# A change to a kernel

A Trainium2 kernel in raw Bass. Each change is traced through the code before it is run; then its result is given, and at the end why.

## The inputs

From the reference program:

~~~python
kernel_name = 'mk_gnn_ffn_d1_gnn_r8_481e9d'
~~~

The reference program's inputs, by name, type and shape:

~~~text
x: float32 [12500, 256]
src: int32 [200000]
dst: int32 [200000]
edge_weight: float32 [200000]
L0_gnn_W1: float32 [256, 256]
L0_gnn_b1: float32 [256]
L0_gnn_W2: float32 [256, 256]
L0_gnn_b2: float32 [256]
L0_ffn_W1: float32 [256, 1024]
L0_ffn_b1: float32 [1024]
L0_ffn_Wg: float32 [1024, 8]
L0_ffn_bg: float32 [8]
L0_ffn_Wd: float32 [8, 1024, 256]
L0_ffn_bd: float32 [8, 256]
~~~

## The kernel

This version passes the check below. Parts that the changes do not touch are left out, as marked.

~~~python
import concourse.bass as bass
from concourse import mybir
from contextlib import ExitStack
P = 128
def bass_gnn_then_routed_ffn(
    nc: bass.Bass,
    x: bass.AP,
    src: bass.AP,
    dst: bass.AP,
    edge_weight: bass.AP,
    gnn_W1: bass.AP,
    gnn_b1: bass.AP,
    gnn_W2: bass.AP,
    gnn_b2: bass.AP,
    ffn_W1: bass.AP,
    ffn_b1: bass.AP,
    ffn_Wg: bass.AP,
    ffn_bg: bass.AP,
    ffn_Wd: bass.AP,
    ffn_bd: bass.AP,
    out: bass.AP,
):
    f32, i32, i16 = mybir.dt.float32, mybir.dt.int32, mybir.dt.int16
    ALU, ACT, AX = mybir.AluOpType, mybir.ActivationFunctionType, mybir.AxisListType
    N, C = x.shape
    E = dst.shape[0]
    HID = ffn_W1.shape[1]
    NX = ffn_Wg.shape[1]
    KC = C // P
    KH = HID // P
    T = 4
    GE = T * P
    W = 96
    SLOTS = 8
    HALF = SLOTS // 2
    ITERS = -(-E // (GE * SLOTS))
    NG = ITERS * SLOTS
    NH = NG // HALF
    NB = -(-N // P)
    LAST = N - (NB - 1) * P
    NPAD = NB * P
    LEAD = 3
    DEPTH = 5
    AGG = NPAD + W
    GCH = -(-NG // P)
    AHEAD = 4
    TBL = NG + AHEAD * HALF
    FULL_ROWS = E // GE
    LAST_EDGES = E - FULL_ROWS * GE
    BODY = (GCH - 1) * P
    TAILG = NG - BODY
    NT = NB + NX - 1
    QB = 4
    RING = 2 * QB
    LB = 7
    LV = 5
    PAY = HID + C
    FAR = float(NT * P)
    PG = P + NX
    PERB = 512 // PG
    FUSED = 2 * PERB
    EPS = 1e-5
    PACK = 14
    KWIN = (N - 1) // W
    LNT = 7
    LNR = LNT * P
    LNC = NB // LNT
    RAWI = LNC // 2 + 1
    LNSHORT = LNC * LNR - N
    assert NH - 1 + LEAD >= NB
    assert SLOTS == 2 * HALF and HALF == 4 and NB < 256 and NPAD < (1 << PACK)
    assert NB % (2 * LB) == 0 and C + (KH - FUSED) * P <= 512 and 0 < TAILG <= 32 and FULL_ROWS > BODY
    assert NB == LNC * LNT and LNC == 2 * (RAWI - 1) and RAWI % 2 == 0 and LNC == 14 and NT % RING == 1 and NH < P
    assert ITERS % 2 == 1 and ITERS > RAWI + 2
    xn_d = nc.dram_tensor("xn_scratch", [N, C], f32, kind="Internal").ap()
    h1_d = nc.dram_tensor("h1_scratch", [NPAD, C], f32, kind="Internal").ap()
    pay_d = nc.dram_tensor("pay_scratch", [NPAD, PAY], f32, kind="Internal").ap()
    ctx = ExitStack()
    with ctx:
        def sb(name, shape, dt=f32):
            return ctx.enter_context(nc.sbuf_tensor(name, shape, dt))
        def ps(name, shape):
            return ctx.enter_context(nc.psum_tensor(name, shape, f32))
        def sem(name):
            return ctx.enter_context(nc.semaphore(name))
# ... lines 86 to 91 left out
        S = sb("S", [P, HALF, T, W])
# ... lines 93 to 104 left out
        ident = sb("ident", [P, P])
# ... lines 106 to 109 left out
        stage = sb("stage", [P, KC, P])
# ... lines 111 to 113 left out
        HT = work[:, 0:HID].rearrange("p (k n) -> p k n", k=KH)
# ... lines 115 to 126 left out
        LG = sb("LG", [P, NB + DEPTH + 1, NX])
        lgflat = LG[:, :, :].rearrange("p b e -> p (b e)")
        lg0 = 0
        def of_logits(*shape):
            nonlocal lg0
            n = 1
            for d in shape:
                n *= d
            lg0 += n
            assert lg0 <= (NB + DEPTH + 1) * NX
            return lgflat[:, lg0 - n:lg0]
# ... lines 138 to 142 left out
        xstd, xrstd, xnmr = (of_logits(LNT) for _ in range(3))
        epsc = sb("epsc", [P, 1])
        prefer = sb("prefer", [P, NX])
        iota_p = sb("iota_p", [P, P])
        iota_w, tnum = iota_p[:, 0:W], iota_p[:, 0:NT]
        node = sb("node", [P, NB])
        lists = sb("lists", [P, 2, NT])
        ids = sb("ids", [P, RING], i32)
        etab = sb("etab", [1, NT], i32)
        flat = aggT[:, :, :].rearrange("p k n -> p (k n)")
        RW = GCH * GE
        def table(n, dt=f32):
            v = flat[:, n * RW:(n + 1) * RW]
            return (v if dt is f32 else v.bitcast(dt)).rearrange("p (c e) -> p c e", c=GCH)
        rdst_i, rsrc_i, rwgt, rdst, rsrc, rrel = table(0, i32), table(1, i32), table(2), table(3), table(4), table(5)
        def gvec(n, dt=f32):
            v = flat[:, 6 * RW + n * GCH:6 * RW + (n + 1) * GCH]
            return v if dt is f32 else v.bitcast(dt)
        def grow(n, dt=f32):
            v = work[0:1, n * GCH * P:(n + 1) * GCH * P]
            return v if dt is f32 else v.bitcast(dt)
        rflat = rows[:, :, :, :].rearrange("p s t c -> p (s t c)")
        def gate(n):
            return rflat[:, n * NB * NX:(n + 1) * NB * NX].rearrange("p (b e) -> p b e", e=NX)
        def per_node(n):
            return rflat[:, 7 * NB * NX + n * NB:7 * NB * NX + (n + 1) * NB]
        wdk = flat[:, 0:NX * KH * C].rearrange("p (k xc) -> p k xc", k=KH)
# ... lines 170 to 172 left out
        obuf = flat[:, o2:o2 + QB * C].rearrange("p (b c) -> p b c", b=QB)
        payx = flat[:, o2 + QB * C:o2 + QB * C + QB * PAY].rearrange("p (b f) -> p b f", b=QB)
        o3 = o2 + QB * C
        lane_is = flat[:, o3:o3 + 2 * LB * P].rearrange("p (s b n) -> p s b n", s=2, b=LB)
        o4 = o3 + 2 * LB * P
        in_tile = work[:, 0:2 * LB * NT].rearrange("p (s b n) -> p s b n", s=2, b=LB)
        tile_is = flat[:, o4:o4 + 4 * LB * NT].rearrange("p (s b v n) -> p s b v n", s=2, b=LB, v=2)
        HTx = work[:, 0:2 * HID].rearrange("p (b k n) -> p b k n", b=2, k=KH)
        assert max(o3 + QB * PAY, o4 + 4 * LB * NT) <= KC * AGG and 6 * RW + 8 * GCH <= KC * AGG
        assert 8 * GCH * P <= 16 * C and 7 * NB * NX + 16 * NB <= SLOTS * T * C
        pA = ps("pA", [P, 2, 512])
        pZ = ps("pZ", [P, 512])
        pT = ps("pT", [P, 512])
        pB = ps("pB", [P, 1024])
        pC = ps("pC", [P, 1024])
        pOV = pZ[:, C:C + KC * W]
        pROW = (pC[0:1, 0:NG], pT[0:1, 0:NG])
        pL = pT[:, 0:2 * NT]
        pF = pC[:, :].rearrange("p (b n) -> p b n", b=2)[:, :, 0:PERB * PG].rearrange("p b (c g) -> p b c g", g=PG)
        pLG = pZ[:, C + KC * W:C + KC * W + NX]
        def group_sum(u):
            at = u % 2 * C
            return pA[:, u // 2, at:at + KC * W]
        block = ctx.enter_context(nc.Block())
        s_held = {e.engine: sem(f"held_{n}") for n, e in
                  (("sync", nc.sync), ("pool", nc.gpsimd), ("dve", nc.vector), ("act", nc.scalar))}
        s_const = sem("constants_ready")
        NCONST = 10
# ... lines 201 to 264 left out
        s_gate = sem("dve_gate_step")
        s_dlog = sem("logits_less_max_ready")
        s_gexp = sem("gate_exp_ready")
        s_oh = sem("choice_ready")
        s_rank = sem("ranks_ready")
        s_in = sem("in_tile_ready")
        s_tile = sem("place_matrices_ready")
        s_tgate = sem("gate_matrices_ready")
        s_lmm = sem("list_products_done")
        s_wd = sem("expert_weights_loaded")
        s_et = sem("dve_expert_table_step")
        s_etr = sem("expert_table_ready")
        s_ids = sem("ids_staged")
        s_pg = [sem(f"payload_gathered_{i}") for i in range(QB)]
        s_eT = sem("expert_tile_transposed")
# ... lines 280 to 282 left out
        s_yb = sem("expert_output_biased")
        s_o = sem("output_tile_ready")
        s_out = [sem(f"output_scattered_{i}") for i in range(QB)]
        def need(eng, semaphore, value):
            if isinstance(value, int) and value < 1:
                return
            eng.wait_ge(semaphore, value)
        def hold(eng, semaphore, value):
            if isinstance(value, int) and value < 1:
                return
            eng.wait_ge(semaphore, value)
            if not isinstance(value, int):
                eng.sem_inc(s_held[eng.engine], 1)
        class Steps:
            def __init__(self, eng, semaphore):
                self.eng, self.sem, self.base, self.n = eng, semaphore, 0, 0
            def then(self, ins, own=False):
                self.n += 1
                ins.then_inc(self.sem, 1)
                (hold if own else need)(self.eng, self.sem, self.base + self.n)
        def within(value, low, high):
            return nc.s_assert_within(value, low, high, skip_runtime_bounds_check_because=
                                      "windows end at the group's largest dst, which is below the number of nodes")
        def runs(eng, count):
            yield 0
            with eng.Fori(1, count - 1) as i:
                yield i
            yield count - 1
        def block_of(j):
            return bass.ds(j * -P + (NB - 1) * P, P)
        def flows(k, j):
            return not isinstance(j, int) or j - k < NB
        def half_flags(eng, layer, h):
            v = eng.value_load(regs[0:1, bass.ds(h, 1), 0 if layer else 3], min_val=0, max_val=(1 << 17) - 1)
            return v >> 16, (v >> 8) & 255, v & 255
        def overflow_windows(eng, g):
            ws = eng.value_load(wins[0:1, bass.ds(g, 1), 0], min_val=0, max_val=NG * P)
            we = eng.value_load(wins[0:1, bass.ds(g, 1), 1], min_val=0, max_val=NG * P)
            return ws, we
        def ticks(eng, start, end, tick):
            with eng.If(start < end):
                with eng.Fori(start, end) as j:
                    tick(nc.s_assert_within(j, 0, NB - 1, skip_runtime_bounds_check_because=
                                            "the table's last end is the number of blocks"))
        @block.sync
        def _(sp):
            tables = ((rsrc_i, src, s_rows[0]), (rdst_i, dst, s_rows[1]), (rwgt, edge_weight, s_rows[2]))
            def body(to, frm, done):
                sp.dma_start(to[:, 0:GCH - 1, :],
                             frm[0:BODY * GE].rearrange("(c p e) -> p c e", p=P, e=GE)).then_inc(done, 16)
            def tail(to, frm, done):
                sp.dma_start(to[0:FULL_ROWS - BODY, GCH - 1, :],
                             frm[BODY * GE:FULL_ROWS * GE].rearrange("(p e) -> p e", e=GE)).then_inc(done, 16)
                sp.dma_start(to[FULL_ROWS - BODY:FULL_ROWS - BODY + 1, GCH - 1, 0:LAST_EDGES],
                             frm[FULL_ROWS * GE:E].rearrange("(a e) -> a e", a=1)).then_inc(done, 16)
# ... lines 338 to 364 left out
            def load_x(j):
                if isinstance(j, int) and j == 0:
                    sp.dma_start(xb[0:LAST, :], x[(NB - 1) * P:N, :]).then_inc(s_xb, 16)
                else:
                    sp.dma_start(xb, x[block_of(j), :]).then_inc(s_xb, 16)
            load_x(0)
            def blocks_io(j, load=None, x1_rows=True, hidden_rows=True):
                if x1_rows or load is not None:
                    sp.wait_ge(s_elu[1], j + 2)
                if load is not None:
                    load()
                if x1_rows:
                    sp.dma_start(pay_d[block_of(j - 1), HID:PAY], x1).then_inc(s_x1st, 16)
                    sp.wait_ge(s_x1st, 16 * j)
                sp.sem_inc(s_free[1], 1)
# ... lines 380 to 389 left out
                blocks_io(j, x1_rows=j == NB)
            sp.wait_ge(s_stage[1], NB + 1)
            for k in range(KH):
                sp.dma_start(wdk[:, k, :].rearrange("p (x c) -> p x c", x=NX),
                             ffn_Wd[:, k * P:(k + 1) * P, :].rearrange("x p c -> p x c")).then_inc(s_wd, 16)
            sp.dma_start(bd, ffn_bd.rearrange("x (a c) -> a (x c)", a=1).to_broadcast([P, NX * C])).then_inc(s_wd, 16)
            sp.wait_ge(s_out[0], 16 * (NT // QB + 1))
            for q in range(1, QB):
                sp.wait_ge(s_out[q], 16 * (NT // QB))
        @block.gpsimd
        def _(pool):
            pool.memset(rdst_i[0:TAILG, GCH - 1, :], N - 1).then_inc(s_rows_clear, 1)
            pool.memset(rsrc_i[0:TAILG, GCH - 1, :], 0).then_inc(s_rows_clear, 1)
            pool.memset(rwgt[0:TAILG, GCH - 1, :], 0.0).then_inc(s_rows_clear, 1)
            pool.memset(ones[:, :], 1.0).then_inc(s_const, 1)
            pool.memset(zeros[:, :, :], 0.0).then_inc(s_const, 1)
            pool.wait_ge(s_const, 2)
            pool.affine_select(out=ident[:, :], in_=ones[:, :], compare_op=ALU.is_equal, fill=0.0, base=0,
                               pattern=[[-1, P]], channel_multiplier=1).then_inc(s_const, 1)
# ... lines 409 to 412 left out
            for t in (tdst, twgt, tsrc):
                pool.memset(t[:, :, NG:TBL], 0.0).then_inc(s_tbl_clear, 1)
            for to, pattern, base, per_lane in ((woff, [[W, KWIN + 1]], 0, 0),
                                                (prefer, [[-1, NX]], NX, 0), (iota_p, [[1, P]], 0, 0),
# ... lines 417 to 419 left out
            def gathers(layer, source, i, par, half):
                for u in range(HALF):
                    s = half * HALF + u
                    if u == 0:
                        hold(pool, s_idx[layer], 2 * i + half + 1)
                    hold(pool, s_mm[layer], SLOTS * i + s + 1)
                    for t in range(T):
                        at = idx[:, 2 * par + half, u, t:t + 1]
                        pool.indirect_dma_start(rows[:, s, t, :], None, source,
                                                bass.IndirectOffsetOnAxis(at, 0))\
                            .then_inc(s_gath[layer][s], 16)
            def iteration(layer, source, i, par):
                for half in range(2):
                    gathers(layer, source, i, par, half)
            pool.wait_ge(s_tcopied, 3 * GCH)
            with pool.Fori(0, RAWI // 2) as q:
                for par in range(2):
                    iteration(0, x, 2 * q + par, par)
            gathers(0, x, RAWI, RAWI % 2, 0)
            pool.wait_ge(s_xst, 16 * LNC + 1)
            gathers(0, xn_d, RAWI, RAWI % 2, 1)
            iteration(0, xn_d, RAWI + 1, (RAWI + 1) % 2)
# ... lines 442 to 444 left out
            iteration(0, xn_d, ITERS - 1, (ITERS - 1) % 2)
            pool.wait_ge(s_h1st, 16 * NB)
            with pool.Fori(0, ITERS // 2) as q:
                for par in range(2):
                    iteration(1, h1_d, 2 * q + par, par)
            iteration(1, h1_d, ITERS - 1, (ITERS - 1) % 2)
            pool.wait_ge(s_payst, 16 * NB)
            pool.wait_ge(s_x1st, 16 * NB)
            def gather(t, q, r):
                hold(pool, s_ids, t + 1)
                pool.indirect_dma_start(payx[:, q, :], None, pay_d,
                                        bass.IndirectOffsetOnAxis(ids[:, r:r + 1], 0)).then_inc(s_pg[q], 16)
            def scatter(t, q, r):
                hold(pool, s_o, t + 3)
                pool.indirect_dma_start(out, bass.IndirectOffsetOnAxis(ids[:, r:r + 1], 0), obuf[:, q, :],
                                        None, bounds_check=N - 1, oob_is_err=False).then_inc(s_out[q], 16)
            for q in range(QB):
                gather(q, q, q)
            for i in runs(pool, NT // RING):
                for r in range(RING):
                    t = RING * i + r
                    scatter(t, r % QB, r)
                    if not isinstance(t, int) or t + QB < NT:
                        gather(t + QB, r % QB, (r + QB) % RING)
            scatter(NT - 1, 0, 0)
        @block.scalar
        def _(act):
            def copy_table(n):
                c = n % GCH
                cnt = P if c < GCH - 1 else TAILG
                act.wait_ge(s_tT, n + 1)
                at = NG - c * P - cnt
                act.activation((tsrc, twgt, tdst)[n // GCH][:, :, at:at + cnt],
                               pB[:, (n % 2) * 512:(n % 2 + 1) * 512].rearrange("p (t g) -> p t g", t=T)[:, :, 0:cnt],
                               ACT.Copy).then_inc(s_tcopied, 1)
            act.wait_ge(s_const, 2)
            act.activation(aggT[:, 1, :], zeros[:, 0, 0:1].to_broadcast([P, AGG]), ACT.Copy).then_inc(s_aggclear, 1)
            for n in range(3 * GCH):
                copy_table(n)
            act.wait_ge(s_const, NCONST)
            act.wait_ge(s_grow, 1)
            act.wait_ge(s_tcopied, 3 * GCH)
            act.activation(aggT[:, 0, :], zeros[:, 0, 0:1].to_broadcast([P, AGG]), ACT.Copy).then_inc(s_aggclear, 1)
            act.wait_ge(s_regs, 1)
            def stage_block(layer, j, h):
                act.wait_ge(s_add[layer], HALF * h + HALF)
                hold(act, s_z[layer], j + 1)
                act.activation(stage[:, :, :], aggT[:, :, block_of(j)],
                               ACT.Copy).then_inc(s_stage[layer], 1)
            def exponent(layer, j):
                act.wait_ge(s_zb[layer], j + 2)
                act.wait_ge(s_elu[layer], j + 1)
                act.activation(zneg[:, :], zb[:, :], ACT.Relu, scale=-1.0).then_inc(s_zneg[layer], 1)
                act.wait_ge(s_zneg[layer], j + 1)
                act.activation(zexp[:, :], zneg[:, :], ACT.Exp, scale=-1.0).then_inc(s_zexp[layer], 1)
            def tick1(j, h):
                if flows(0, j):
                    stage_block(0, j, h)
                exponent(0, j)
                if flows(0, j):
                    hold(act, s_stage[0], j + 2)
                    act.activation(aggT[:, :, block_of(j)], zeros[:, :, :], ACT.Copy).then_inc(s_blkclear, 1)
            def tick2(j, h):
                if flows(0, j):
                    stage_block(1, j, h)
                if flows(1, j):
                    exponent(1, j)
                if flows(2, j):
                    act.wait_ge(s_var2, j + 1)
                    act.wait_ge(s_xn2, j + 1)
                    act.activation(bstd[:, 0:1], bmv[:, 1:2], ACT.Sqrt, bias=epsc[:, :]).then_inc(s_std2, 1)
                act.wait_ge(s_hback, j + 2)
                act.wait_ge(s_payfree, j + 1)
                act.activation(payh[:, 0:FUSED * P].rearrange("p (b c n) -> p b c n", b=2, n=P), pF[:, :, :, 0:P],
                               ACT.Copy)
                act.activation(payh[:, FUSED * P:], pT[:, C:C + (KH - FUSED) * P], ACT.Copy).then_inc(s_payc, 1)
                if flows(4, j):
                    act.wait_ge(s_hb, j + 2)
                    act.wait_ge(s_log, j + 2)
                    act.activation(HT, hid, ACT.Gelu).then_inc(s_gelu, 1)
            for sm in (s_stage[0], s_zexp[0], s_stage[1], s_zexp[1], s_std2, s_gelu, s_payc):
                act.sem_inc(sm, 1)
            def chunk_rows(c):
                at = c * LNR - ((c + 3) >> 4) * LNSHORT - ((c + 2) >> 4) * LNR
                return bass.ds(at if isinstance(c, int) else nc.s_assert_within(
                    at, 0, N - LNR, skip_runtime_bounds_check_because="the last chunk ends at the last row"), LNR)
            def load_chunk(c, buf):
                act.dma_start(xc[buf], x[chunk_rows(c), :].rearrange("(p t) f -> p t f", t=LNT)).then_inc(s_xin, 16)
            def row_root(pair, s):
                act.wait_ge(s_var, pair + 1)
                act.activation(std[:, s:s + 2, :], mv[:, s:s + 2, :, 1], ACT.Sqrt, bias=epsc[:, :]).then_inc(s_std, 1)
            def row_normalise(pair, s):
                act.wait_ge(s_nmr, pair + 1)
                for n in range(2):
                    for t in range(T):
                        last = act.activation(rows[:, s + n, t, :], rows[:, s + n, t, :], ACT.Identity,
                                              bias=nmr[:, s + n, t:t + 1], scale=rstd[:, s + n, t:t + 1])
                    last.then_inc(s_na, 1)
            def chunk_root(c):
                act.wait_ge(s_xvar, c + 1)
                act.activation(xstd[:, :], xmv[:, :, 1], ACT.Sqrt, bias=epsc[:, :]).then_inc(s_xstd, 1)
            def chunk_normalise(c, buf):
                act.wait_ge(s_xnmr, c + 1)
                for t in range(LNT):
                    last = act.activation(xc[buf][:, t, :], xc[buf][:, t, :], ACT.Identity,
                                          bias=xnmr[:, t:t + 1], scale=xrstd[:, t:t + 1])
                last.then_inc(s_xna, 1)
            def chunk_store(c, buf):
                hold(act, s_xna, c + 1)
                act.dma_start(xn_d[chunk_rows(c), :].rearrange("(p t) f -> p t f", t=LNT), xc[buf])\
                   .then_inc(s_xst, 16)
# ... lines 556 to 583 left out
            for layer in range(2):
# ... lines 585 to 591 left out
                if layer == 0:
                    tick1(NB, None)
            for j in range(NB, NB + DEPTH):
                tick2(j, None)
            act.wait_ge(s_dlog, 1)
            act.activation(gate(1), gate(0), ACT.Exp).then_inc(s_gexp, 1)
            GATE, NUM = per_node(4), per_node(12)
            for c in range(NB // LB):
                n = c % 2
                need(act, s_lmm, c - 1)
                act.wait_ge(s_in, c + 1)
                for k in range(LB):
                    b = c * LB + k
                    if k >= LV:
                        act.activation(tile_is[:, n, k, 0, :], in_tile[:, n, k, :], ACT.Copy, scale=NUM[:, b:b + 1])
                    last = act.activation(tile_is[:, n, k, 1, :], in_tile[:, n, k, :], ACT.Copy, scale=GATE[:, b:b + 1])
                last.then_inc(s_tgate, 1)
            def copy_half(t, b2):
                act.wait_ge(s_eT, t + 1)
                act.wait_ge(s_y, t + 1)
                act.activation(HTx[:, b2, 0:KH // 2, :],
                               (pB, pC)[b2][:, 0:512].rearrange("p (k n) -> p k n", k=KH // 2),
                               ACT.Copy).then_inc(s_eTa, 1)
            with act.Fori(0, NT // 2) as i:
                for b2 in range(2):
# ... lines 617 to 619 left out
        def _(dve):
# ... lines 621 to 623 left out
            def stage_idx(layer, h, at):
                to = idx[:, bass.ds(at, 1), :, :].rearrange("p a g t -> p (a g) t")
                v.tensor_copy(to, tsrc[:, :, bass.ds(h * HALF, HALF)].rearrange("p t g -> p g t"))\
                 .then_inc(s_idx[layer], 1)
            def tables():
# ... lines 629 to 635 left out
                LO, HI, D, Q = gvec(0), gvec(1), gvec(2), gvec(3)
# ... lines 637 to 660 left out
            dve.wait_ge(s_const, 4)
            v.tensor_copy(identg[:, :, 0:P], ident[:, :].unsqueeze(1).to_broadcast([P, KH, P])).then_inc(s_const, 1)
            dve.wait_ge(s_grow, 1)
            LOr, HIr, NVf, INC, STA = grow(1, i32), grow(0), grow(2), grow(3), grow(4)
# ... lines 665 to 678 left out
            A, B, R = grow(5), grow(6), grow(7, i32)
            FL = grow(2)
            FLX = (grow(1), grow(2))
# ... lines 682 to 704 left out
            for word, ends, to in ((0, A1, 3), (1, A, 0)):
                F = FLX[word]
# ... lines 707 to 722 left out
            def build_S(layer, g, half):
                dve.wait_ge(s_mm[layer], g + (SLOTS - HALF + 1))
                for t in range(T):
                    last = v.tensor_scalar(S[:, half, t, :], iota_w[:, :], tdst[:, t, bass.ds(g, 1)],
                                           twgt[:, t, bass.ds(g, 1)], ALU.is_equal, ALU.mult)
                last.then_inc(s_S[layer], 1)
            def overflow(layer, g, base):
                ws, we = overflow_windows(dve, g)
                with dve.If(ws < we):
                    with dve.Fori(ws, we) as w:
                        k = within(w - ws + 1, 1, KWIN)
                        v.tensor_scalar(cur[:, :], tdst[:, :, bass.ds(g, 1)].rearrange("p t g -> p (t g)"),
                                        woff[:, bass.ds(k, 1)], None, ALU.subtract).then_inc(s_ovc[layer], 1)
                        dve.wait_ge(s_ovc[layer], w + 1)
                        for t in range(T):
# ... lines 738 to 746 left out
            def bases_of(h, u):
                pair = dve.value_load(regs[0:1, bass.ds(h, 1), 1 + u // 2], min_val=0,
                                      max_val=(1 << 2 * PACK) - 1)
                return [nc.s_assert_within(one, 0, N - 1, skip_runtime_bounds_check_because=
                                           "a dst is below the number of nodes")
                        for one in (pair & ((1 << PACK) - 1), pair >> PACK)]
            def wide_groups(layer, h):
                hold(dve, s_add[layer], HALF * h + HALF)
                for u in range(0, HALF, 2):
                    bases = bases_of(h, u)
                    for n in range(2):
                        overflow(layer, HALF * h + u + n, bases[n])
            def pair_ready(layer, h, u):
                bases = bases_of(h, u)
                dve.wait_ge(s_mm[layer], HALF * h + u + 2 + SLOTS)
                return bases
            def edges_group(layer, h, u, base):
                g = HALF * h + u
                hold(dve, s_add[layer], g + HALF)
                to = aggT[:, :, bass.ds(base, W)]
                v.tensor_tensor(to, to, group_sum(u).rearrange("p (k n) -> p k n", k=KC), ALU.add)\
                 .then_inc(s_add[layer], 1)
                build_S(layer, g + HALF, u)
            def row_statistics(pair, s, value):
                for n in range(2):
                    dve.wait_ge(s_gath[0][s + n], value)
                    for t in range(T):
                        last = v.bn_stats(stats[:, s + n, t, :], rows[:, s + n, t, :])
                last.then_inc(s_st, 1)
                hold(dve, s_st, pair + 1)
                for n in range(2):
                    for t in range(T):
                        last = v.bn_aggr(mv[:, s + n, t, :], stats[:, s + n, t, :])
                last.then_inc(s_var, 1)
            def row_scales(pair, s):
                dve.wait_ge(s_std, pair + 1)
                v.reciprocal(rstd[:, s:s + 2, :], std[:, s:s + 2, :]).then_inc(s_rstd, 1)
                dve.wait_ge(s_rstd, pair + 1)
                v.scalar_tensor_tensor(out=nmr[:, s:s + 2, :], in0=mv[:, s:s + 2, :, 0], scalar=-1.0,
                                       in1=rstd[:, s:s + 2, :], op0=ALU.mult, op1=ALU.mult).then_inc(s_nmr, 1)
            def chunk_statistics(c, buf):
                dve.wait_ge(s_xin, 16 * (c + 1))
                for t in range(LNT):
                    last = v.bn_stats(xstats[:, t, :], xc[buf][:, t, :])
                last.then_inc(s_xs, 1)
                hold(dve, s_xs, c + 1)
                for t in range(LNT):
                    last = v.bn_aggr(xmv[:, t, :], xstats[:, t, :])
                last.then_inc(s_xvar, 1)
            def chunk_scales(c):
                dve.wait_ge(s_xstd, c + 1)
                v.reciprocal(xrstd[:, :], xstd[:, :]).then_inc(s_xrstd, 1)
                dve.wait_ge(s_xrstd, c + 1)
                v.scalar_tensor_tensor(out=xnmr[:, :], in0=xmv[:, :, 0], scalar=-1.0, in1=xrstd[:, :],
                                       op0=ALU.mult, op1=ALU.mult).then_inc(s_xnmr, 1)
            def z_biased(layer, j):
                dve.wait_ge(s_z[layer], j + 1)
                dve.wait_ge(s_zexp[layer], j + 1)
                dve.wait_ge(s_elu[layer], j + 1)
                v.tensor_tensor(zb[:, :], pZ[:, 0:C], brow[:, layer * C:(layer + 1) * C], ALU.add)\
                 .then_inc(s_zb[layer], 1)
            def elu(layer, j, to):
                dve.wait_ge(s_zexp[layer], j + 2)
                v.tensor_scalar(zexp[:, :], zexp[:, :], -1.0, None, ALU.add).then_inc(s_eln[layer], 1)
                if layer == 0:
                    dve.wait_ge(s_free[0], j + 1)
                dve.wait_ge(s_eln[layer], j + 1)
                return v.scalar_tensor_tensor(out=to, in0=zb[:, :], scalar=0.0, in1=zexp[:, :],
                                              op0=ALU.max, op1=ALU.add)
            def tick1(j):
                z_biased(0, j)
                elu(0, j, hout).then_inc(s_elu[0], 1)
            bc = Steps(dve, s_tick)
            def logits_before(j):
                dve.wait_ge(s_payc, j + 1)
                dve.wait_ge(s_log, j + 1)
                v.tensor_reduce(lgpart[:, 0, :], pF[:, :, :, P:PG].rearrange("p b c e -> p e b c"),
                                axis=AX.XY, op=ALU.add)
                v.tensor_tensor(lgpart[:, 1, :], pLG, brow[:, 2 * C:2 * C + NX], ALU.add).then_inc(s_lgp, 1)
                dve.wait_ge(s_lgp, j + 1)
                v.tensor_tensor(LG[:, bass.ds(j * -1 + (NB + DEPTH), 1), :].rearrange("p b e -> p (b e)"), lgpart[:, 0, :],
                                lgpart[:, 1, :], ALU.add).then_inc(s_lg, 1)
            def tick2(j):
                bc.base, bc.n = 3 * j, 0
                if flows(1, j):
                    z_biased(1, j)
                logits_before(j)
                if flows(3, j):
                    dve.wait_ge(s_xT, j + 1)
                    dve.wait_ge(s_hT, j + 1)
                    v.tensor_copy(xnT, pT[:, 0:C].rearrange("p (k n) -> p k n", k=KC)).then_inc(s_xTc, 1)
                if flows(4, j):
                    dve.wait_ge(s_hT, j + 1)
                    dve.wait_ge(s_gelu, j + 1)
                    v.tensor_tensor(hid, pB[:, :].rearrange("p (k n) -> p k n", k=KH),
                                    b1col[:, :].unsqueeze(2).to_broadcast([P, KH, P]), ALU.add).then_inc(s_hb, 1)
                if flows(1, j):
                    bc.then(elu(1, j, zb[:, :]))
                if flows(2, j):
                    dve.wait_ge(s_std2, j + 2)
                    bc.then(v.reciprocal(bstd[:, 1:2], bstd[:, 0:1]))
                    dve.wait_ge(s_xT, j + 1)
                    v.tensor_scalar(xn2, x1, bmv[:, 0:1], bstd[:, 1:2], ALU.subtract, ALU.mult).then_inc(s_xn2, 1)
                if flows(1, j):
                    dve.wait_ge(s_xb, 16 * (j + 1))
                    dve.wait_ge(s_free[1], j + 1)
                    dve.wait_ge(s_xn2, j + 2)
                    v.tensor_tensor(x1, zb[:, :], xb, ALU.add).then_inc(s_elu[1], 1)
                    dve.wait_ge(s_elu[1], j + 2)
                    bc.then(v.bn_stats(bstat[:, :], x1), own=True)
                    v.bn_aggr(bmv[:, :], bstat[:, :]).then_inc(s_var2, 1)
# ... lines 858 to 923 left out
            DL, EX, SC, OH, CNT, INC, PL = (gate(n) for n in range(7))
            MX, EM, SM, RS, GATE, SMX, VAL, AT, FARV, PLACE, TIL, LAN, NUM = (per_node(n) for n in range(13))
            PLi, TLi = (per_node(n).bitcast(i32) for n in (13, 14))
            def wide(a):
                return a.unsqueeze(2).to_broadcast([P, NB, NX])
            def across(a):
                return a.unsqueeze(1).to_broadcast([P, NB, NX])
# ... lines 931 to 937 left out
            gc.then(v.tensor_tensor(SC, SC, across(prefer[:, :]), ALU.mult))
            gc.then(v.tensor_reduce(SMX, SC, axis=AX.X, op=ALU.max))
            gc.then(v.tensor_tensor(SC, SC, wide(SMX), ALU.is_equal))
            v.tensor_tensor(OH, SC, wide(VAL), ALU.mult).then_inc(s_oh, 1)
            gc.then(v.tensor_reduce(SM, EX, axis=AX.X, op=ALU.add))
            gc.then(v.reciprocal(RS, SM))
            gc.then(v.tensor_tensor(GATE, EM, RS, ALU.mult))
            dve.wait_ge(s_rank, 1)
            HB = NB // 2
            for n in range(2):
                gc.then(v.tensor_copy(CNT[:, n * HB:(n + 1) * HB, :],
                                      pC[:, n * 512:n * 512 + HB * NX].rearrange("p (b e) -> p b e", e=NX)))
            for e in range(NX):
# ... lines 951 to 973 left out
            gc.then(v.scalar_tensor_tensor(out=LAN, in0=TIL, scalar=-float(P), in1=PLACE,
                                           op0=ALU.mult, op1=ALU.add))
            gc.then(v.tensor_scalar(NUM, node[:, :], -float(N), None, ALU.add))
            for c in range(NB // LB):
                n = c % 2
                need(dve, s_lmm, c - 1)
                need(dve, s_tgate, c - 1)
                def blocks(a, width, count=LB):
                    return a[:, c * LB:c * LB + count].unsqueeze(2).to_broadcast([P, count, width])
                v.tensor_tensor(in_tile[:, n, :, :], tnum[:, :].unsqueeze(1).to_broadcast([P, LB, NT]),
                                blocks(TIL, NT), ALU.is_equal).then_inc(s_in, 1)
                v.tensor_tensor(lane_is[:, n, :, :], iota_p[:, :].unsqueeze(1).to_broadcast([P, LB, P]),
                                blocks(LAN, P), ALU.is_equal)
                dve.wait_ge(s_in, c + 1)
                v.tensor_tensor(tile_is[:, n, 0:LV, 0, :], in_tile[:, n, 0:LV, :], blocks(NUM, NT, LV), ALU.mult)\
                 .then_inc(s_tile, 1)
            dve.wait_ge(s_lmm, NB // LB)
            et = Steps(dve, s_et)
            et.then(v.tensor_scalar(lists[:, 0, :], pL[:, 0:NT], float(N), None, ALU.add))
            et.then(v.tensor_copy(lists[:, 1, :], pL[:, NT:2 * NT]))
            def stage_ids(t, r):
                v.tensor_copy(ids[:, r:r + 1], lists[:, 0, bass.ds(t, 1)]).then_inc(s_ids, 1)
            for q in range(QB):
                stage_ids(q, q)
            starts = starts[0:1, :]
            ex, tmp = zneg[0:1, 0:NT], zneg[0:1, NT:2 * NT]
            et.then(v.memset(ex, 0.0))
            for e in range(1, NX):
                et.then(v.tensor_scalar(tmp, tnum[0:1, :], starts[:, e:e + 1], None, ALU.is_ge))
                et.then(v.tensor_tensor(ex, ex, tmp, ALU.add))
            v.tensor_scalar(etab[0:1, :], ex, float(C), None, ALU.mult).then_inc(s_etr, 1)
            dve.wait_ge(s_wd, 16 * (KH + 1))
            dve.wait_ge(s_etr, 1)
            def copy_half(t, b2):
                dve.wait_ge(s_eT, t + 1)
                v.tensor_copy(HTx[:, b2, KH // 2:KH, :],
                              (pB, pC)[b2][:, 512:1024].rearrange("p (k n) -> p k n", k=KH // 2)).then_inc(s_eTd, 1)
            def output(t, q):
                ec = dve.value_load(etab[0:1, bass.ds(t, 1)], min_val=0, max_val=(NX - 1) * C)
                dve.wait_ge(s_y, t + 3)
                v.tensor_tensor(obuf[:, q, :], pA[:, q % 2, 0:C], bd[:, bass.ds(ec, C)], ALU.add).then_inc(s_yb, 1)
                dve.wait_ge(s_yb, t + 1)
                v.scalar_tensor_tensor(out=obuf[:, q, :], in0=obuf[:, q, :], scalar=lists[:, 1, bass.ds(t, 1)],
                                       in1=payx[:, q, HID:PAY], op0=ALU.mult, op1=ALU.add).then_inc(s_o, 1)
            copy_half(0, 0)
            for i in runs(dve, NT // RING):
                for r in range(RING):
                    t, q = RING * i + r, r % QB
                    copy_half(t + 1, (r + 1) % 2)
                    need(dve, s_out[q], 16 * (2 * i + r // QB))
                    output(t, q)
                    if not isinstance(t, int) or t + QB < NT:
                        stage_ids(t + QB, (r + QB) % RING)
            dve.wait_ge(s_out[0], 16 * (NT // QB))
            output(NT - 1, 0)
        @block.tensor
        def _(pe):
            mm = nc.tensor.matmul
            for layer in range(2):
                pe.sem_inc(s_mm[layer], SLOTS)
            pe.wait_ge(s_const, 4)
            def transposed(n, rowtable, c):
                cnt = P if c < GCH - 1 else TAILG
                need(pe, s_tcopied, n - 1)
                for t in range(T):
                    at = (n % 2) * 512 + t * P
                    last = mm(pB[:, at:at + cnt], rowtable[0:cnt, c, t * P:(t + 1) * P],
                              flip[0:cnt, P - cnt:P], start=True, stop=True)
                last.then_inc(s_tT, 1)
# ... lines 1043 to 1065 left out
            def products(slot, Sx, to, semaphore):
                for k in range(KC):
                    for t in range(T):
                        last = mm(to[:, k * W:(k + 1) * W], rows[:, slot, t, k * P:(k + 1) * P], Sx[:, t, :],
                                  start=(t == 0), stop=(t == T - 1))
                last.then_inc(semaphore, 1)
            def z_part(layer, j):
                wg = (wg1, wg2)[layer]
                pe.wait_ge(s_stage[layer], j + 2)
                pe.wait_ge(s_zb[layer], j + 2)
                for k in range(KC):
                    last = mm(pZ[:, 0:C], stage[:, k, :], wg[:, k, :], start=(k == 0), stop=(k == KC - 1))
                last.then_inc(s_z[layer], 1)
            def tick1(j):
                z_part(0, j)
            def tick2(j):
                if flows(4, j - 1):
                    pe.wait_ge(s_gelu, j + 1)
                pe.wait_ge(s_payc, j + 1)
                pe.wait_ge(s_lg, j + 2)
                for m in range(FUSED):
                    mm(pF[:, m // PERB, m % PERB, :], HT[:, m, :], identg[:, m, :], start=True, stop=True)
                if flows(3, j):
                    pe.wait_ge(s_xTc, j + 2)
                for m in range(FUSED, KH):
                    at = C + (m - FUSED) * P
                    last = nc.tensor.transpose(pT[:, at:at + P], HT[:, m, :], ident[:, :])
                last.then_inc(s_hback, 1)
                if flows(1, j):
                    pe.wait_ge(s_zb[1], j + 2)
                for m in range(FUSED, KH):
                    last = mm(pLG, HT[:, m, :], identg[:, m, P:PG], start=(m == FUSED), stop=(m == KH - 1))
                last.then_inc(s_log, 1)
                if flows(3, j):
                    pe.wait_ge(s_hb, j + 2)
                    for m in range(KH):
                        for k in range(KC):
                            last = mm(pB[:, m * P:(m + 1) * P], w1[:, k, m * P:(m + 1) * P], xnT[:, k, :],
                                      start=(k == 0), stop=(k == KC - 1))
                    last.then_inc(s_hT, 1)
                if flows(0, j):
                    z_part(1, j)
                if flows(2, j):
                    pe.wait_ge(s_xn2, j + 2)
                    pe.wait_ge(s_payc, j + 2)
                    for k in range(KC):
                        last = nc.tensor.transpose(pT[:, k * P:(k + 1) * P], xn2[:, k * P:(k + 1) * P], ident[:, :])
                    last.then_inc(s_xT, 1)
            def rows_ready(layer, i, h, u, half, raw):
                if raw:
                    pe.wait_ge(s_na, HALF * h + u + 1)
                else:
                    pe.wait_ge(s_gath[layer][half * HALF + u], 16 * T * (i + 1))
# ... lines 1119 to 1155 left out
            HB = NB // 2
            for to, what in ((pB, upto), (pC, ones)):
                for n in range(2):
                    last = mm(to[:, n * 512:n * 512 + HB * NX], what[:, :],
                              gate(3)[:, n * HB:(n + 1) * HB, :].rearrange("p b e -> p (b e)"), start=True, stop=True)
            last.then_inc(s_rank, 1)
            pe.wait_ge(s_xTc, NB + 3)
            for i in runs(pe, NB // (2 * LB)):
                for n in range(2):
                    pe.wait_ge(s_tile, 2 * i + n + 1)
                    pe.wait_ge(s_tgate, 2 * i + n + 1)
                    for k in range(LB):
                        outer = isinstance(i, int)
                        last = mm(pL, lane_is[:, n, k, :], tile_is[:, n, k, :, :].rearrange("p v n -> p (v n)"),
                                  start=(outer and i == 0 and n == 0 and k == 0),
                                  stop=(outer and i > 0 and n == 1 and k == LB - 1))
                    last.then_inc(s_lmm, 1)
            pe.wait_ge(s_wd, 16 * (KH + 1))
            pe.wait_ge(s_etr, 1)
            def transpose_tile(i, q):
                pe.wait_ge(s_pg[q], 16 * (i + 1))
                for m in range(KH):
                    last = nc.tensor.transpose((pB, pC)[q % 2][:, m * P:(m + 1) * P],
                                               payx[:, q, m * P:(m + 1) * P], ident[:, :])
                last.then_inc(s_eT, 1)
            def expert(t, q):
                ec = pe.value_load(etab[0:1, bass.ds(t, 1)], min_val=0, max_val=(NX - 1) * C)
                pe.wait_ge(s_o, t + 1)
                pe.wait_ge(s_eTa, t + 1)
                pe.wait_ge(s_eTd, t + 1)
                for m in range(KH):
                    last = mm(pA[:, q % 2, 0:C], HTx[:, q % 2, m, :], wdk[:, m, bass.ds(ec, C)],
                              start=(m == 0), stop=(m == KH - 1))
                last.then_inc(s_y, 1)
# ... lines 1190 to 1195 left out
_INS = ['x', 'src', 'dst', 'edge_weight', 'L0_gnn_W1', 'L0_gnn_b1', 'L0_gnn_W2', 'L0_gnn_b2',
        'L0_ffn_W1', 'L0_ffn_b1', 'L0_ffn_Wg', 'L0_ffn_bg', 'L0_ffn_Wd', 'L0_ffn_bd']
def kernel(**inputs):
# ... lines 1199 to 1204 left out
    for name in _INS:
        a = _np.ascontiguousarray(inputs[name])
        arrays[f"in_{name}_dram"] = a
        args.append(nc.dram_tensor(f"in_{name}_dram", a.shape, _mybir.dt.from_np(a.dtype), kind="ExternalInput").ap())
    args.append(nc.dram_tensor("out_0_dram", inputs['x'].shape, _mybir.dt.float32, kind="ExternalOutput").ap())
# ... lines 1210 to 1214 left out
~~~

## The check

Each version is built for the chip and then run in the instruction-level simulator with its race detector on. The run must end, and the outputs must be finite and agree with the reference within bounds. A version can fail by a data race, a semaphore race, a deadlock, NaN or inf, wrong values, a read of memory that it has not written, or a refusal by the build. The simulator fills memory that was never written with NaN and refuses most reads of bytes that still belong to an earlier tile.

## Change 1, to the kernel above

~~~diff
--- before.py
+++ after.py
@@ -53,7 +53,6 @@
     QB = 4
     RING = 2 * QB
     LB = 7
-    LV = 5
     PAY = HID + C
     FAR = float(NT * P)
     PG = P + NX
@@ -74,6 +73,7 @@
     assert ITERS % 2 == 1 and ITERS > RAWI + 2
     xn_d = nc.dram_tensor("xn_scratch", [N, C], f32, kind="Internal").ap()
     h1_d = nc.dram_tensor("h1_scratch", [NPAD, C], f32, kind="Internal").ap()
+    gate_d = nc.dram_tensor("gate_scratch", [NB, P], f32, kind="Internal").ap()
     pay_d = nc.dram_tensor("pay_scratch", [NPAD, PAY], f32, kind="Internal").ap()
     ctx = ExitStack()
     with ctx:
@@ -146,7 +146,8 @@
         iota_p = sb("iota_p", [P, P])
         iota_w, tnum = iota_p[:, 0:W], iota_p[:, 0:NT]
         node = sb("node", [P, NB])
-        lists = sb("lists", [P, 2, NT])
+        lists = sb("lists", [P, NT])
+        gates = sb("gates", [P, QB])
         ids = sb("ids", [P, RING], i32)
         etab = sb("etab", [1, NT], i32)
         flat = aggT[:, :, :].rearrange("p k n -> p (k n)")
@@ -176,9 +177,9 @@
         lane_is = flat[:, o3:o3 + 2 * LB * P].rearrange("p (s b n) -> p s b n", s=2, b=LB)
         o4 = o3 + 2 * LB * P
         in_tile = work[:, 0:2 * LB * NT].rearrange("p (s b n) -> p s b n", s=2, b=LB)
-        tile_is = flat[:, o4:o4 + 4 * LB * NT].rearrange("p (s b v n) -> p s b v n", s=2, b=LB, v=2)
+        tile_is = flat[:, o4:o4 + 2 * LB * NT].rearrange("p (s b n) -> p s b n", s=2, b=LB)
         HTx = work[:, 0:2 * HID].rearrange("p (b k n) -> p b k n", b=2, k=KH)
-        assert max(o3 + QB * PAY, o4 + 4 * LB * NT) <= KC * AGG and 6 * RW + 8 * GCH <= KC * AGG
+        assert max(o3 + QB * PAY, o4 + 2 * LB * NT) <= KC * AGG and 6 * RW + 8 * GCH <= KC * AGG
         assert 8 * GCH * P <= 16 * C and 7 * NB * NX + 16 * NB <= SLOTS * T * C
         pA = ps("pA", [P, 2, 512])
         pZ = ps("pZ", [P, 512])
@@ -187,7 +188,8 @@
         pC = ps("pC", [P, 1024])
         pOV = pZ[:, C:C + KC * W]
         pROW = (pC[0:1, 0:NG], pT[0:1, 0:NG])
-        pL = pT[:, 0:2 * NT]
+        pL = pT[:, 0:NT]
+        pG = pZ[0:NB, 0:P]
         pF = pC[:, :].rearrange("p (b n) -> p b n", b=2)[:, :, 0:PERB * PG].rearrange("p b (c g) -> p b c g", g=PG)
         pLG = pZ[:, C + KC * W:C + KC * W + NX]
         def group_sum(u):
@@ -268,8 +270,13 @@
         s_oh = sem("choice_ready")
         s_rank = sem("ranks_ready")
         s_in = sem("in_tile_ready")
+        s_lane = sem("lane_matrices_ready")
         s_tile = sem("place_matrices_ready")
-        s_tgate = sem("gate_matrices_ready")
+        s_gfin = sem("gates_ready")
+        s_gT = sem("gates_transposed")
+        s_gTc = sem("gates_transpose_copied")
+        s_gst = sem("gates_stored")
+        s_gg = [sem(f"gates_gathered_{i}") for i in range(QB)]
         s_lmm = sem("list_products_done")
         s_wd = sem("expert_weights_loaded")
         s_et = sem("dve_expert_table_step")
@@ -393,6 +400,8 @@
                 sp.dma_start(wdk[:, k, :].rearrange("p (x c) -> p x c", x=NX),
                              ffn_Wd[:, k * P:(k + 1) * P, :].rearrange("x p c -> p x c")).then_inc(s_wd, 16)
             sp.dma_start(bd, ffn_bd.rearrange("x (a c) -> a (x c)", a=1).to_broadcast([P, NX * C])).then_inc(s_wd, 16)
+            sp.wait_ge(s_gTc, 1)
+            sp.dma_start(gate_d, stage[0:NB, 0, :]).then_inc(s_gst, 16)
             sp.wait_ge(s_out[0], 16 * (NT // QB + 1))
             for q in range(1, QB):
                 sp.wait_ge(s_out[q], 16 * (NT // QB))
@@ -454,18 +463,26 @@
                 hold(pool, s_ids, t + 1)
                 pool.indirect_dma_start(payx[:, q, :], None, pay_d,
                                         bass.IndirectOffsetOnAxis(ids[:, r:r + 1], 0)).then_inc(s_pg[q], 16)
+            def gather_gates(t, q, r):
+                hold(pool, s_o, t - QB + 3)
+                pool.indirect_dma_start(gates[:, q:q + 1], None, gate_d.rearrange("b (p a) -> (b p) a", a=1),
+                                        bass.IndirectOffsetOnAxis(ids[:, r:r + 1], 0)).then_inc(s_gg[q], 16)
             def scatter(t, q, r):
                 hold(pool, s_o, t + 3)
                 pool.indirect_dma_start(out, bass.IndirectOffsetOnAxis(ids[:, r:r + 1], 0), obuf[:, q, :],
                                         None, bounds_check=N - 1, oob_is_err=False).then_inc(s_out[q], 16)
             for q in range(QB):
                 gather(q, q, q)
+            pool.wait_ge(s_gst, 16)
+            for q in range(QB):
+                gather_gates(q, q, q)
             for i in runs(pool, NT // RING):
                 for r in range(RING):
                     t = RING * i + r
                     scatter(t, r % QB, r)
                     if not isinstance(t, int) or t + QB < NT:
                         gather(t + QB, r % QB, (r + QB) % RING)
+                        gather_gates(t + QB, r % QB, (r + QB) % RING)
             scatter(NT - 1, 0, 0)
         @block.scalar
         def _(act):
@@ -595,17 +612,18 @@
                 tick2(j, None)
             act.wait_ge(s_dlog, 1)
             act.activation(gate(1), gate(0), ACT.Exp).then_inc(s_gexp, 1)
-            GATE, NUM = per_node(4), per_node(12)
+            NUM = per_node(12)
             for c in range(NB // LB):
                 n = c % 2
                 need(act, s_lmm, c - 1)
                 act.wait_ge(s_in, c + 1)
                 for k in range(LB):
-                    b = c * LB + k
-                    if k >= LV:
-                        act.activation(tile_is[:, n, k, 0, :], in_tile[:, n, k, :], ACT.Copy, scale=NUM[:, b:b + 1])
-                    last = act.activation(tile_is[:, n, k, 1, :], in_tile[:, n, k, :], ACT.Copy, scale=GATE[:, b:b + 1])
-                last.then_inc(s_tgate, 1)
+                    last = act.activation(tile_is[:, n, k, :], in_tile[:, n, k, :], ACT.Copy,
+                                          scale=NUM[:, c * LB + k:c * LB + k + 1])
+                last.then_inc(s_tile, 1)
+                if c == 1:
+                    act.wait_ge(s_gT, 1)
+                    act.activation(stage[0:NB, 0, :], pG, ACT.Copy).then_inc(s_gTc, 1)
             def copy_half(t, b2):
                 act.wait_ge(s_eT, t + 1)
                 act.wait_ge(s_y, t + 1)
@@ -941,7 +959,7 @@
             v.tensor_tensor(OH, SC, wide(VAL), ALU.mult).then_inc(s_oh, 1)
             gc.then(v.tensor_reduce(SM, EX, axis=AX.X, op=ALU.add))
             gc.then(v.reciprocal(RS, SM))
-            gc.then(v.tensor_tensor(GATE, EM, RS, ALU.mult))
+            v.tensor_tensor(GATE, EM, RS, ALU.mult).then_inc(s_gfin, 1)
             dve.wait_ge(s_rank, 1)
             HB = NB // 2
             for n in range(2):
@@ -977,22 +995,18 @@
             for c in range(NB // LB):
                 n = c % 2
                 need(dve, s_lmm, c - 1)
-                need(dve, s_tgate, c - 1)
-                def blocks(a, width, count=LB):
-                    return a[:, c * LB:c * LB + count].unsqueeze(2).to_broadcast([P, count, width])
+                need(dve, s_tile, c - 1)
+                def blocks(a, width):
+                    return a[:, c * LB:c * LB + LB].unsqueeze(2).to_broadcast([P, LB, width])
                 v.tensor_tensor(in_tile[:, n, :, :], tnum[:, :].unsqueeze(1).to_broadcast([P, LB, NT]),
                                 blocks(TIL, NT), ALU.is_equal).then_inc(s_in, 1)
                 v.tensor_tensor(lane_is[:, n, :, :], iota_p[:, :].unsqueeze(1).to_broadcast([P, LB, P]),
-                                blocks(LAN, P), ALU.is_equal)
-                dve.wait_ge(s_in, c + 1)
-                v.tensor_tensor(tile_is[:, n, 0:LV, 0, :], in_tile[:, n, 0:LV, :], blocks(NUM, NT, LV), ALU.mult)\
-                 .then_inc(s_tile, 1)
+                                blocks(LAN, P), ALU.is_equal).then_inc(s_lane, 1)
             dve.wait_ge(s_lmm, NB // LB)
             et = Steps(dve, s_et)
-            et.then(v.tensor_scalar(lists[:, 0, :], pL[:, 0:NT], float(N), None, ALU.add))
-            et.then(v.tensor_copy(lists[:, 1, :], pL[:, NT:2 * NT]))
+            et.then(v.tensor_scalar(lists[:, :], pL, float(N), None, ALU.add))
             def stage_ids(t, r):
-                v.tensor_copy(ids[:, r:r + 1], lists[:, 0, bass.ds(t, 1)]).then_inc(s_ids, 1)
+                v.tensor_copy(ids[:, r:r + 1], lists[:, bass.ds(t, 1)]).then_inc(s_ids, 1)
             for q in range(QB):
                 stage_ids(q, q)
             starts = starts[0:1, :]
@@ -1013,7 +1027,7 @@
                 dve.wait_ge(s_y, t + 3)
                 v.tensor_tensor(obuf[:, q, :], pA[:, q % 2, 0:C], bd[:, bass.ds(ec, C)], ALU.add).then_inc(s_yb, 1)
                 dve.wait_ge(s_yb, t + 1)
-                v.scalar_tensor_tensor(out=obuf[:, q, :], in0=obuf[:, q, :], scalar=lists[:, 1, bass.ds(t, 1)],
+                v.scalar_tensor_tensor(out=obuf[:, q, :], in0=obuf[:, q, :], scalar=gates[:, q:q + 1],
                                        in1=payx[:, q, HID:PAY], op0=ALU.mult, op1=ALU.add).then_inc(s_o, 1)
             copy_half(0, 0)
             for i in runs(dve, NT // RING):
@@ -1159,14 +1173,16 @@
                     last = mm(to[:, n * 512:n * 512 + HB * NX], what[:, :],
                               gate(3)[:, n * HB:(n + 1) * HB, :].rearrange("p b e -> p (b e)"), start=True, stop=True)
             last.then_inc(s_rank, 1)
+            pe.wait_ge(s_gfin, 1)
+            nc.tensor.transpose(pG, per_node(4), ident[:, :]).then_inc(s_gT, 1)
             pe.wait_ge(s_xTc, NB + 3)
             for i in runs(pe, NB // (2 * LB)):
                 for n in range(2):
                     pe.wait_ge(s_tile, 2 * i + n + 1)
-                    pe.wait_ge(s_tgate, 2 * i + n + 1)
+                    pe.wait_ge(s_lane, 2 * i + n + 1)
                     for k in range(LB):
                         outer = isinstance(i, int)
-                        last = mm(pL, lane_is[:, n, k, :], tile_is[:, n, k, :, :].rearrange("p v n -> p (v n)"),
+                        last = mm(pL, lane_is[:, n, k, :], tile_is[:, n, k, :],
                                   start=(outer and i == 0 and n == 0 and k == 0),
                                   stop=(outer and i > 0 and n == 1 and k == LB - 1))
                     last.then_inc(s_lmm, 1)
~~~

### Trace

1. The diff, hunk by hunk.
- `LV` goes; a DRAM tensor `gate_d` [NB, P] is added.
- SBUF: `lists` shrinks to [P, NT]; `gates` [P, QB] is new; `tile_is` loses its v axis.
- PSUM: `pL` becomes `pT[:, 0:NT]`; `pG` = `pZ[0:NB, 0:P]` is new.
- Semaphores: `s_tgate` goes; `s_lane`, `s_gfin`, `s_gT`, `s_gTc`, `s_gst` and four `s_gg` come.
- Sync: waits `s_gTc`, then stores `stage[0:NB, 0, :]` to `gate_d`.
- Pool: `gather_gates` fills `gates[:, q:q + 1]`, with four prologue calls after `s_gst` and one per later tile.
- Scalar: fills all of `tile_is` and, at c == 1, copies `pG` to `stage`.
- Vector: GATE increments `s_gfin`; `lane_is` increments `s_lane`; `tile_is` is no longer written; `lists` keeps only ids; `output` uses `gates[:, q:q + 1]`.
- Tensor: transposes `per_node(4)` into `pG`; the list product has NT columns.

2. Shapes. NB == LNC * LNT = 14 * 7 = 98, so `pG` is 98 partitions by 128 fp32, 512 bytes, inside the one bank of `pZ`. The transpose takes [128, 98] with the full `ident` and gives [98, 128]. ScalarE reads PSUM and writes SBUF, which is legal. `gate_d` is [98, 128], and `"b (p a) -> (b p) a"` makes row b*128+p hold GATE[p, b]. SBUF shrinks overall, since `lists` loses NT columns and `gates` adds four.

3. Who writes GATE before the transpose? `v.tensor_tensor(GATE, EM, RS, ALU.mult).then_inc(s_gfin, 1)` does, and the tensor queue has `pe.wait_ge(s_gfin, 1)`. RS was waited on by `gc.then(v.reciprocal(RS, SM))`. Taking GATE out of `gc` does not shift later counts, because `Steps.then` counts only its own calls. Part of the vector code that follows is left out; GATE has its own vector `per_node(4)`.

4. Does `pG` collide in the bank of `pZ`? Its earlier users are `z_part`, the `pLG` products, `z_biased` and `logits_before`. The vector reads come ahead of the gate code, and `logits_before` waits on `s_lgp` after reading `pLG`. The transpose waits on `s_gfin`, raised later by that queue. The scalar copy waits on `s_gT`. No later printed line writes `pZ`. Closed.

5. Can `stage[0:NB, 0, :]` be overwritten while `z_part` reads it? The scalar copy waits on `s_gT`, raised by a tensor instruction after every `z_part`; the skill's TensorE page says matmuls complete in program order. Sync waits on `s_gTc` before the store. Closed.

6. Does the new chain deadlock? The scalar engine at c == 1 has raised `s_tile` to 2, then waits on `s_gT`. That needs `s_gfin` and `s_rank`; neither depends on c == 1 work. The tensor queue passes the transpose before its list loop. Sync reaches `s_gTc` after loads that need only `s_stage[1]`, and its later `s_out` waits follow the store. Pool waits for `s_gst` after four payload gathers that need `s_ids` 1 to 4. No cycle.

7. List buffers. Trip c = 0: vector writes `in_tile[0]` and raises `s_in` to 1; scalar waits for 1, writes seven blocks of `tile_is[0]`, and raises `s_tile` to 1; tensor waits for `s_tile` 1 and `s_lane` 1. Trip c = 2 reuses slot 0: vector needs `s_lmm` 1 and `s_tile` 1, scalar needs `s_lmm` 1. Last trip c = 13: both need `s_lmm` 12, slot 1's previous product (c = 11). Every reader of each slot is covered. NUM was waited on through `gc.then` before the first `s_in`.

8. The first product starts the accumulation over NT columns and the rest add. The vector read waits `s_lmm` at 14. `lists[:, :]` is waited on through `et` before `stage_ids`. Closed.

9. Gathering the gates. `gather_gates(t, q, r)` reads `ids[:, r]`; the preceding `gather` for the same t has held for `s_ids` t + 1. Is `ids[:, r]` overwritten too soon? The ring has eight slots, and `stage_ids(t + QB, ...)` for tile t + 8 comes after `output(t + 4)`, which waits for `s_out[q]` of tile t. That proves the scatter done; whether the gate gather's read of `ids[:, r]` is covered too is left open here.

10. Overwrite of `gates[:, q]`: `hold(pool, s_o, t - QB + 3)`. For t = 4 this is `s_o` 3; `expert` waits `s_o` t + 1 and `scatter` waits t + 3, which fits a preload of two. So 3 means `output(0)` is complete. The old gate has been read before it is replaced. Closed for that read.

11. Are the gathered gates waited on before being read? The write is `pool.indirect_dma_start(gates[:, q:q + 1], ...).then_inc(s_gg[q], 16)`. The read is `scalar=gates[:, q:q + 1]` in `output`. Its waits are `need(dve, s_out[q], ...)`, `s_y` t + 3 and `s_yb` t + 1. No line added by the diff waits on `s_gg`; since the name is new, unchanged hidden lines cannot use it either.

12. Does another chain order it? For t = 0: `s_y` comes from `expert(0, ...)`, which waits `s_eTa`/`s_eTd`, which follow `s_eT`, which follows `pe.wait_ge(s_pg[0], 16)`. `s_pg[0]` is raised by the payload gather, issued before `gather_gates(0, 0, 0)`. A semaphore from an earlier DMA says nothing about a later one. `s_out[0]` is not waited on for t = 0 (value 0).

13. A middle tile, t = 12, q = 0: `output` waits for `s_out[0]` at 48, which covers the scatters of tiles 0, 4 and 8. Pool issues scatter 8, then gather 12, then `gather_gates(12, ...)`. Scatter 8 precedes the gate gather, so its completion proves nothing about the gather. The last tile, t = NT - 1, has `s_out[0]`, `s_y` and `s_yb`, and none of them covers its gate gather. The Trainium skill's DMA page says that DMAs on one queue are not ordered in completion and only the full semaphore increment shows that data landed. Even FIFO completion would not help tile 0 or the last tile, as there the gate gather is the later one.

14. Could the issue's timing cover it? The first gate gather is issued after four payload gathers and `s_gst`; `expert(0)` may be done in that time or not. No semaphore path joins them, so the write of `gates[:, 0]` and its read are unordered on every schedule. If the read came first it would also meet unwritten bytes, a consequence of the same missing wait.

15. Weighing. The list product, the `pG` transpose, the store and the overwrite guard's order after the old read all close. The gate gather's completion goes to `s_gg[q]`, on which nothing waits, while the vector engine reads `gates[:, q]`. The forecast is a data race on `gates` in SBUF; a never-written read is a lesser, schedule-dependent form of it.

Verdict before the run: it fails with a data race (chance of passing: 3 in 100).

### Result

The version failed with a data race.

~~~text
RaceCondition: Single-core race (core 0)
READ(gates) without proper synchronization with prior op WRITE(gates) that updates gates_gathered_0 to 16, but this READ only waited on gates_gathered_0 >= 0. The prior op is SDMA packets on SWDGE queue 0 (qPoolDynamic) engines 0,1,2,3,4,5,6,7,8,9,10,11,12,13,14,15 (#3140 on engine 0).
Prior Instruction I-1574 :  PL DMACopy out=[dt.float32@gates_set:[[4, 128], [1, 1]]] in=[dt.float32@gate_scratch_set:[[1, 12544], [1, 1]], dt.int32@ids_set:[[8, 128], [1, 1]], R[Pool_last_index_1572]] queue=qPoolDynamic mode=Copy oob_is_err=True cce_op=AluOpType.bypass single_packet=False ant_dge_precooked=False  update:S[gates_gathered_0]+=16
Current Instruction I-8673 : DVE TensorScalarPtr wait:S[expert_output_biased]>=1 out=[dt.float32@aggT_set+18432:[[25280, 128], [1, 256]]] in=[dt.float32@aggT_set+18432:[[25280, 128], [1, 256]], dt.float32@gates_set:[[4, 128], [1, 1]], dt.float32@aggT_set+20480:[[25280, 128], [1, 256]]] op0=AluOpType.mult reverse0=False op1=AluOpType.add reverse1=False apply_transpose=False is_tensor_scalar_addr=False is_scalar_tensor_tensor=True is_tensor_tensor_scan=False negate_second_output=False  update:S[output_tile_ready]++1
~~~

## Trying a fix

Step 11 found it: DVE I-8673 reads `gates` in `output(0, 0)` behind `s_yb` >= 1, while Pool's I-1574 raises `gates_gathered_0` to 16 and the read waited only for 0. Each `output` needs its tile's full `s_gg[q]` count, which also closes step 9's `ids` reuse.

~~~diff
--- before.py
+++ after.py
@@ -1036,8 +1036,10 @@
                     copy_half(t + 1, (r + 1) % 2)
                     need(dve, s_out[q], 16 * (2 * i + r // QB))
+                    need(dve, s_gg[q], 16 * (2 * i + r // QB + 1))
                     output(t, q)
                     if not isinstance(t, int) or t + QB < NT:
                         stage_ids(t + QB, (r + QB) % RING)
             dve.wait_ge(s_out[0], 16 * (NT // QB))
+            dve.wait_ge(s_gg[0], 16 * (NT // QB + 1))
             output(NT - 1, 0)
         @block.tensor
~~~

Tile t is gather number t // QB + 1 on its semaphore, so the loop waits 16 * (2 * i + r // QB + 1) and the last tile 16 * (NT // QB + 1). The next gather on that semaphore holds for this tile's `s_o`, so no uncounted increment races. Pool issues each gate gather needing only `output` of four tiles earlier, so no cycle forms. The remaining risk is a fault hidden behind the first, such as in the gate values or left-out lines. Chance of passing: 88 in 100.

The patched version passed the check.

The pass bears out that the missing `s_gg` waits were the fault; the patched version was not run on a chip. The patch cures it and keeps the whole change. Standing before `output`, the wait also holds back the bias add, which reads no gate; before `scalar_tensor_tensor` would do. The forecast's "needing only `output` of four tiles earlier" is too narrow: `pool.wait_ge(s_gst, 16)` and `hold(pool, s_ids, t + 1)` also come first.

## Why change 1 failed

The deciding rule is the Trainium skill's DMA page: data has landed only once the full increment has arrived, and placing DMAs on one queue is no substitute for a wait on that count. Before the change the gates came from `lists[:, 1, :]`, which the vector engine wrote itself and waited on through `et`, so no DMA stood between. A chip could multiply by unwritten or stale gates. That outcome was not run.

The trace in hindsight. The forecast was right, and steps 11 and 12 decided it. Step 4's list of the earlier users of `pZ` is incomplete: it misses `pOV = pZ[:, C:C + KC * W]`, whose users are in left-out lines. Step 10 rested on a guess that `s_o` starts at 2, since the preload is in left-out lines; the wait values in `expert` and `scatter` fit it. The try's sentence that the next gather holds for this tile's `s_o` rests on the same guess. Step 3 left EM's wait to left-out lines. Step 9 left open whether the gate gather's read of `ids` is covered; the added wait covers it before `stage_ids` reuses the column. The patched version keeps the `pG` transpose, the `gate_d` store and the list products, so the simulator raises nothing against steps 4 to 8.

To carry over. When a change moves an operand from a compute-written tile to a DMA with its own semaphore, find a wait for that DMA's full count ahead of the read, on the consumer's queue or in a chain that leads to it. A wait on an earlier DMA of the same queue does not cover it.
